# A change to a kernel

A Trainium2 kernel in raw Bass. Each change is traced through the code before it is run; then its result is given, and at the end why.

## The inputs

From the reference program:

~~~python
kernel_name = 'mk_metaformer_d1_conv_nhwc128_2ec4f1'
~~~

The reference program's inputs, by name, type and shape:

~~~text
x: float32 [4, 32, 128, 128]
L0_conv_key_w: float32 [1, 16, 16, 9, 2]
L0_conv_key_skip_w: float32 [1, 16]
L0_conv_key_skip_b: float32 [16]
L0_conv_query_w: float32 [1, 16, 16, 9, 2]
L0_conv_query_skip_w: float32 [1, 16]
L0_conv_query_skip_b: float32 [16]
L0_conv_value_w: float32 [1, 16, 16, 9, 2]
L0_conv_value_skip_w: float32 [1, 16]
L0_conv_value_skip_b: float32 [16]
L0_conv_proj_w: float32 [16, 1, 32, 17, 2]
L0_conv_proj_skip_w: float32 [16, 1]
L0_conv_proj_skip_b: float32 [1]
L0_conv_norm1_g: float32 [1]
L0_conv_norm1_b: float32 [1]
L0_conv_attn_norm_g: float32 [1]
L0_conv_attn_norm_b: float32 [1]
L0_conv_norm2_g: float32 [1]
L0_conv_norm2_b: float32 [1]
L0_conv_mixer_w1: float32 [1, 1, 32, 17, 2]
L0_conv_mixer_skip_w1: float32 [1, 1]
L0_conv_mixer_skip_b1: float32 [1]
L0_conv_mixer_norm_g1: float32 [1]
L0_conv_mixer_norm_b1: float32 [1]
L0_conv_mixer_w2: float32 [1, 1, 32, 17, 2]
L0_conv_mixer_skip_w2: float32 [1, 1]
L0_conv_mixer_skip_b2: float32 [1]
L0_conv_mixer_norm_g2: float32 [1]
L0_conv_mixer_norm_b2: float32 [1]
L0_conv_mixer_out_g: float32 [1]
L0_conv_mixer_out_b: float32 [1]
L0_ffn_W: float32 [128, 128]
L0_ffn_V: float32 [128, 128]
L0_ffn_gamma: float32 [128]
L0_ffn_beta: float32 [128]
~~~

## The kernel

This version passes the check below. Parts that the changes do not touch are left out, as marked.

~~~python
from contextlib import ExitStack
import numpy as np
import concourse.bass as bass
from concourse import mybir
F32 = mybir.dt.float32
I32 = mybir.dt.int32
ALU = mybir.AluOpType
ACT = mybir.ActivationFunctionType
AX = mybir.AxisListType
NT, H, W = 128, 128, 128
NB, TB = 4, 32
NH, HG = 16, 4
MH, MW = 32, 16
MODES = MW * 2 * MH
LH, LW = 16, 8
NF = 65
PIX = H * W
LN_C_EPS, EPS = 1e-6, 1e-5
XC = 8
XR = H // XC
LN_DVE, LN_POOL = 2, 4
KA_POOL = 20
G4 = NT // 4
P2_T = 12
LAG_P2, LAG_M2 = 6, 9
LAG_LN, LAG_TR, LAG_MV, LAG_W, LAG_WX, LAG_BN = 6, 7, 8, 9, 10, 11
STEPS, BURN = 16, 10
Q = H // STEPS
CHUNKS = TB * Q
GR, QG = 4, Q // 4
TOL = 1e-6
FUNCS = [("c", 0), ("c", 32)] + [("c", k) for k in range(1, 32)] + [("s", k) for k in range(1, 33)]
COS = {k: i for i, (f, k) in enumerate(FUNCS) if f == "c"}
SIN = {k: i for i, (f, k) in enumerate(FUNCS) if f == "s"}
SCALARS = ["norm1_g", "attn_norm_g", "attn_norm_b", "norm2_g", "norm2_b", "mixer_norm_g1",
           "mixer_norm_b1", "mixer_norm_g2", "mixer_out_g", "mixer_out_b", "mixer_skip_w1",
           "mixer_skip_b1", "mixer_skip_w2"]
ROW_AT = {n: (i, 1) for i, n in enumerate(SCALARS)}
for _i, _n in enumerate(["query_skip_w", "key_skip_w", "value_skip_w", "proj_skip_w"]):
    ROW_AT[_n] = (len(SCALARS) + NH * _i, NH)
ROW_W = len(SCALARS) + 4 * NH
ROW_AT["mixer_w1"] = (ROW_W, MH * 17 * 2)
ROW_AT["mixer_w2"] = (ROW_W + MH * 17 * 2, MH * 17 * 2)
ROW_N = ROW_W + 2 * MH * 17 * 2
def constants():
    n = np.arange(128)
    def func(f, k):
        a = 2 * np.pi * n * k / 128
        return np.cos(a) if f == "c" else np.sin(a)
    half = np.array([2 ** -0.5 if f == "c" and k in (0, 32) else 1 for f, k in FUNCS])
    basis = np.stack([func(f, k) for f, k in FUNCS], 1) / 128 * half
    g = np.zeros((128, 64))
    for k in range(32):
        g[:, k] = func("c", k) * (1 if k == 0 else 2 ** 0.5)
    for k in range(1, 32):
        g[:, 31 + k] = func("s", k) * 2 ** 0.5
    g = g * 8 / 128
    gram = g * 2 ** 0.5
    edge = np.zeros((128, 2, 64))
    for i, (f, k) in enumerate(FUNCS[:64]):
        edge[:, 0, i] = func(f, k) * half[i]
        edge[:, 1, i] = {"c": 1, "s": -1}[f] * func("s" if f == "c" else "c", k) * half[i]
    edge = edge.reshape(128, 128) / 128 * (8 / 128 * 2 ** 0.5)
    h = np.concatenate([np.arange(16), np.arange(-16, 0)])
# ... lines 65 to 74 left out
    for j in range(4):
        block[32 * j:32 * j + 16, 128 * j:128 * j + 128] = 2 * cw.T[1:17]
        block[32 * j + 16:32 * j + 32, 128 * j:128 * j + 128] = 2 * sw.T[1:17]
    at, out, x = {}, [], 0
    for name, p in (("ident", np.eye(128)), ("basis", basis), ("gram", gram), ("edge", edge),
                    ("row_modes", row_modes), ("col_modes", col_modes), ("basis17", basis17),
                    ("fr", fr), ("block", block), ("ones", np.ones((128, 128)))):
        at[name] = (x, p.shape[1])
        out.append(p)
        x += p.shape[1]
    return np.concatenate(out, 1).astype(np.float32), at
CONST, CONST_AT = constants()
def metaformer(nc, t, out):
# ... lines 88 to 91 left out
    with ctx:
        def sb(name, shape, dt=F32):
            return ctx.enter_context(nc.sbuf_tensor(name, shape, dt))
        def sem(name):
            return ctx.enter_context(nc.semaphore(name))
        PS = ctx.enter_context(nc.psum_tensor("PS", [128, 8, 512], F32))
        CST = sb("CST", [128, CONST.shape[1]])
        def const(name):
            a, n = CONST_AT[name]
            return CST[:, a:a + n]
        ident, basis, gram_fn, edge_fn = const("ident"), const("basis"), const("gram"), const("edge")
        row_modes, col_modes, basis17 = const("row_modes"), const("col_modes"), const("basis17")
# ... lines 104 to 107 left out
        SML = sb("SML", [128, 2624])
        FLAG = sb("FLAG", [1, 1], I32)
        def flat(a):
            n = 1
            for k in a.shape:
                n *= k
            names = "abcde"[:len(a.shape)]
            v = a.rearrange(" ".join(names) + " -> (" + " ".join(names) + ")") if len(names) > 1 else a
            return v.unsqueeze(0)
        x_t = BIG1[:, :].rearrange("t (h w) -> t h w", w=W)
        m1 = BIG1[:, :].rearrange("h (t w) -> h t w", w=W)
# ... lines 119 to 125 left out
        u_q = BIG2[:, 10240:12288].rearrange("m (n t) -> m n t", t=NT)
        scr = BIG2[:, 12288:12800].rearrange("t (n s) -> t n s", s=TB)
        prob = BIG2[:, 12800:13312].rearrange("t (n s) -> t n s", s=TB)
        stmp = BIG2[:, 13312:13824].rearrange("t (n s) -> t n s", s=TB)
        edge_t = BIG2[0:64, 14020:14148]
        g_s = BIG2[:, 14148:14276]
# ... lines 132 to 137 left out
        g_c = BIG2[:, 15204:15236]
        sel_x = BIG2[:, 15272:15784].rearrange("t (b p) -> t b p", b=NB)
        sel_w = BIG2[0:NH, 15784:16296].rearrange("n (g p) -> n g p", g=4)
        sq_dump = BIG2[:, 12288:13312]
# ... lines 142 to 160 left out
        PRM = BIG3[:, 12544:12544 + ROW_N]
# ... lines 162 to 169 left out
        def prod(n):
            hg, b = n // 4, n % 4
            v = BIG2[:, 4096 + 2048 * b:6144 + 2048 * b] if hg % 2 else (
                BIG2[:, 2048 * b:2048 * b + 2048] if b < 2 else BIG3[:, 4096 + 2048 * b:6144 + 2048 * b])
            return v.rearrange("p (a w v h) -> p a w v h", a=2, v=2, h=MH)
        zt = BIG3[0:64, 0:4096].rearrange("k (t p) -> k t p", p=32)
        ta1 = BIG3[:, 4096:8192].rearrange("k (g n) -> k g n", n=H)
# ... lines 177 to 189 left out
        wx = BIG3[:, :].rearrange("d (t h) -> d t h", h=H)
        y_s = BIG3[:, :].rearrange("d (q j t) -> d q j t", q=Q, t=NT)
        ts = SML[:, 0:1024]
        ln_w = SML[:, 0:1024].rearrange("w (k t h) -> w k t h", k=2, h=H)
# ... lines 194 to 199 left out
        w_t = SML[:, 1280:1408]
        v_t = SML[:, 1408:1536]
        sc = SML[:, 1536:1600]
        kap = SML[:, 1600:1728]
# ... lines 204 to 212 left out
        def s(name):
            if name not in scn:
                scn[name] = len(scn)
                assert len(scn) <= 64
            return sc[:, scn[name]:scn[name] + 1]
        def prm(name):
            a, n = ROW_AT[name]
            return PRM[:, a:a + n]
        def modes(a):
            return a.rearrange("t (w v h) -> t w v h", v=2, h=MH)
        z3_1 = BIG3[:, 4096:5632].rearrange("t (w k h) -> t w k h", k=3, h=MH)
        z3_2 = BIG3[:, 9216:10752].rearrange("t (w k h) -> t w k h", k=3, h=MH)
        sems = {}
        def S(name):
            if name not in sems:
                sems[name] = sem(name)
            return sems[name]
        def bank(k):
            return PS[:, k, :]
        cx_ps = PS[:, 0:2, :].rearrange("t a n -> t (a n)")
        y_ps = PS[:, 2:4, :].rearrange("t a n -> t (a n)")
# ... lines 234 to 237 left out
        def emptied(e, name, n):
            if (n + 1) // 2:
                e.wait_ge(S(name + "_act"), (n + 1) // 2)
            if n // 2:
                e.wait_ge(S(name + "_dve"), n // 2)
        def empty(e, name, n0, n1, move):
            act = e is scalar_engine
            for n in range(n0, n1):
                if (n % 2 == 0) == act:
                    e.wait_ge(S(name + "_filled"), n + 1)
                    move(e, n).then_inc(S(name + ("_act" if act else "_dve")), 1)
        def copy(e, o, i):
            return e.activation(o, i, ACT.Copy) if e is scalar_engine else e.tensor_copy(o, i)
        def move_col(e, n):
            return copy(e, x_w[:, 4 * n:4 * n + 4, :].rearrange("w h t -> w (h t)"), bank(n % 4))
        def move_p1(e, n):
            k = P1_N[n]
            return copy(e, p1[:, :, 7 * n:7 * n + k],
                        PS[:, n % 4, 0:NF * k].rearrange("h (t f) -> h f t", f=NF))
        def move_rx(e, n):
            return copy(e, rx[:, 4 * n:4 * n + 4, :].rearrange("f j t -> f (j t)"), bank(n % 4))
        def move_zt(base):
            return lambda e, n: copy(e, zt[:, :, 4 * n:4 * n + 4],
                                     PS[0:64, base + n % 4, :].rearrange("k (p t) -> k t p", p=4))
        def move_ta(ta, base):
            return lambda e, n: copy(e, ta[:, 4 * n:4 * n + 4, :].rearrange("k g n -> k (g n)"),
                                     bank(base + n % 4))
        def move_p2(e, n):
            k = P2_N[n]
            return copy(e, p2[:, :, P2_T * n:P2_T * n + k],
                        PS[:, 4 + n % 4, 0:33 * k].rearrange("w (t f) -> w f t", f=33))
        def empty_p2(e, i):
            g = i - LAG_M2
            if g >= 0 and (g % (P2_T // 4) == P2_T // 4 - 1 or g == G4 - 1):
                n = 4 * g // P2_T
                empty(e, "p2", n, n + 1, move_p2)
        def move_lnw(e, n):
            return copy(e, ln_w[:, n % 2, :, :].rearrange("w t h -> w (t h)"), bank(n % 2))
        def at(states, g, j):
            return states[:, QG * g:QG * g + QG, bass.ds(j, 1), :]
        def sums(g, dj):
            return PS[:, g + GR * dj, 0:QG * NT].rearrange("d (q j t) -> d q j t", q=QG, t=NT)
        def recur(e, sweep, starts=None, judge=None):
            sweep(1, 0, STEPS - BURN)
            if starts:
                starts(BURN + 1)
            sweep(BURN + 2, BURN, 0)
            done = BURN + 2 + STEPS
            if judge:
                judge(done)
            e.wait_ge(S("judged"), 1)
            again = e.value_load(FLAG[0:1, 0:1], min_val=0, max_val=1)
            with e.If(again > 0):
                with e.Fori(0, CHUNKS - 1) as i:
                    if starts:
                        starts(i * (STEPS + 1) + done)
                    sweep(i * (STEPS + 1) + (done + 1), i * STEPS + (BURN + STEPS), 0)
                e.wait_ge(S("state"), GR * (done + (STEPS + 1) * (CHUNKS - 1)))
            e.wait_ge(S("state"), GR * done)
        scalar_engine = nc.scalar
        small = ctx.enter_context(nc.allow_non_contiguous_dma("weights' columns"))
        block = ctx.enter_context(nc.Block())
        @block.sync
        def _(sp):
            sp.dma_start(ident, t["const"][:, 0:128]).then_inc(S("ident_in"), 16)
            for c in range(XC):
                rows = slice(XR * c, XR * c + XR)
                sp.dma_start(x_t[:, rows, :], x_tok[:, rows, :]).then_inc(S(f"x_in{c}"), 16)
            sp.dma_start(CST[:, 128:], t["const"][:, 128:]).then_inc(S("const_in"), 16)
            for name, (a, n) in ROW_AT.items():
                sp.dma_start(row1[:, a:a + n], flat(t[name])).then_inc(S("row_in"), 16)
            sp.dma_start(wcp[:, 0:1088], t["proj_w"].rearrange("n o h w v -> n (o h w v)")).then_inc(S("w_in"), 16)
            for name, a in (("value_w", 1088), ("key_w", 1376), ("query_w", 1664)):
                sp.dma_start(wcp[:, a:a + 288], t[name].rearrange("o n h w v -> n (o h w v)")).then_inc(S("w_in"), 16)
            sp.dma_start(wcp[:, 1952:1953], t["value_skip_w"].rearrange("o n -> n o")).then_inc(S("w_in"), 16)
            sp.dma_start(wcp[:, 1953:1954], t["proj_skip_w"]).then_inc(S("w_in"), 16)
            sp.dma_start(w_t, t["W"]).then_inc(S("w_in"), 16)
            sp.dma_start(v_t, t["V"]).then_inc(S("w_in"), 16)
            sp.dma_start(s("gamma"), t["gamma"].unsqueeze(1)).then_inc(S("w_in"), 16)
            sp.dma_start(s("beta"), t["beta"].unsqueeze(1)).then_inc(S("w_in"), 16)
            sp.wait_ge(S("y_filled"), 1)
            for g in range(G4):
                if g >= 3:
                    sp.wait_ge(S("xa"), g - 2)
                sp.dma_start(stage[:, g % 3, :, :],
                             x_row[:, 4 * g:4 * g + 4, :]).then_inc(S(f"stage_in{g % 3}"), 16)
# ... lines 324 to 328 left out
        SMALL_IN = 10
        @block.gpsimd
        def _(pool):
            seq = [0]
            def link(ins):
                seq[0] += 1
                ins.then_inc(S("pool_seq"), 1)
                pool.wait_ge(S("pool_seq"), seq[0])
# ... lines 337 to 349 left out
            def b(part, lo=None, w=MW):
                v = w_proj[:, :, 1:1 + w, part] if lo is None else w_proj[:, lo, 1:1 + w, part]
                return v.rearrange("n h w -> n w h")
            def a(part, k):
                return w_val[:, 8 * k:8 * k + 8, 1:9, part].rearrange("n h w -> n w h")
            for part in range(2):
                link(pool.tensor_scalar(wy[:, :, part, :], b(part), wv, None, ALU.mult))
            for k, lo in enumerate(lows):
                tk = tmp[:, 0:LW, 8 * k:8 * k + 8]
                for part, (p, q, op) in ((0, (0, 0, ALU.add)), (0, (1, 1, ALU.subtract)),
                                      (1, (0, 1, ALU.add)), (1, (1, 0, ALU.add))):
                    o = wy[:, 0:LW, part, lo]
# ... lines 362 to 370 left out
            for k in range(4):
                pool.tensor_copy(sel_x[:, k, :].rearrange("t (n s) -> t n s", n=HG),
                                 ident[:, TB * k:TB * k + TB].unsqueeze(1).to_broadcast([128, HG, TB]))
                last = pool.tensor_copy(sel_w[:, k, :].rearrange("m (n s) -> m n s", n=HG),
                                        ident[0:NH, HG * k:HG * k + HG].unsqueeze(2).to_broadcast([NH, HG, TB]))
            last.then_inc(S("wy"), 1)
            pool.wait_ge(S("m_low"), 1)
            mb = mqk[:, 1, :].unsqueeze(2).to_broadcast([128, NH, NT])
            xb = [xlow_t[:, k, :].unsqueeze(1).to_broadcast([128, NH, NT]) for k in range(2)]
            pool.tensor_tensor(u_p, mb, xb[1], ALU.mult).then_inc(S("u_prod"), 1)
            pool.tensor_tensor(u_q, mb, xb[0], ALU.mult).then_inc(S("u_prod"), 1)
# ... lines 382 to 393 left out
            for g in range(KA_POOL):
# ... lines 395 to 397 left out
                w = slice(4 * g, 4 * g + 4)
                pool.tensor_tensor(m1[:, :, w], a0[:, :, w], kap.unsqueeze(2).to_broadcast([128, NT, 4]),
                                   ALU.mult).then_inc(S("ka0"), 1)
            pool.wait_ge(S("ka0"), 32)
# ... lines 402 to 418 left out
        def _(pe):
            def mm(o, l, rhs, start=True, stop=True, **k):
                return pe.matmul(o, l, rhs, start=start, stop=stop, **k)
            def tr(o, i):
                n = i.partition_size() if callable(i.partition_size) else i.partition_size
                return pe.matmul(o, i, ident[0:n, 0:n], is_transpose=True, start=True, stop=True)
            def gram(n):
                emptied(pe, "col", n + 1)
                for h in range(4 * n, 4 * n + 4):
                    last = mm(PS[:, 7, 0:128], x_w[:, h, :], x_w[:, h, :], h == 0, h == H - 1)
                return last
            pe.wait_ge(S("ident_in"), 16)
            for c in range(XC):
# ... lines 432 to 456 left out
            tr(PS[:, 5, 0:128], w_t)
            tr(PS[:, 5, 128:256], v_t).then_inc(S("wt_filled"), 1)
            for n in range(28, 31):
                gram(n)
# ... lines 461 to 522 left out
            def attend(hg):
                for n in range(4 * hg, 4 * hg + 4):
                    pe.wait_ge(S("prod_dve"), n + 1)
                    pe.wait_ge(S("prod_pool"), n + 1)
                for a in range(2):
                    for k in range(2):
                        for b in range(NB):
                            tb = slice(TB * b, TB * b + TB)
                            rhs = prod(4 * hg + b)[:, a, 8 * k:8 * k + 8, :, :].rearrange("p w v h -> p (w v h)")
                            last = mm(PS[tb, 2 + k, :], prob_t[:, hg, tb], rhs, hg == 0 and a == 0,
                                      hg == 3 and a == 1, skip_group_check=True)
                return last
            pe.wait_ge(S("prob"), 1)
            for k in range(4):
# ... lines 537 to 604 left out
            for k, (bk, a) in X1_AT.items():
                n = 68 if 0 < k < 16 else 34
                o, fn = PS[:, bk, a:a + n], p2[:, k, :]
                cos = col_modes[:, 0:34].unsqueeze(1).to_broadcast([128, n // 34, 34])
                last = mm(o, fn, cos, True, k == 0)
                if k:
                    sin = col_modes[:, 34:102] if k < 16 else col_modes[:, 68:102]
                    last = mm(o, p2[:, 16 + k, :], sin, False, True)
            last.then_inc(S("x1_filled"), 1)
# ... lines 614 to 620 left out
            mm(PS[:, 3, 384:512], fr[0:64, :], z0t).then_inc(S("g0_filled"), 1)
            pe.wait_ge(S("z3_2"), 1)
            pe.wait_ge(S("g0"), 1)
            inverse(2, z3_2, ta2, 4, 0, None, None)
            emptied(pe, "ta2", 8)
            for i in range(G4 + LAG_W):
                if i < G4:
                    if i >= 4:
                        pe.wait_ge(S("x1"), i - 3)
                    mm(bank(4 + i % 4), ta2[:, i, :], block_w).then_inc(S("b2_filled"), 1)
                g = i - LAG_TR
                if 0 <= g < G4:
                    pe.wait_ge(S("ln2_act"), g + 1)
                    pe.wait_ge(S("ln2_dve"), g + 1)
                    pe.wait_ge(S("ln2_pool"), g + 1)
                    if g >= 2:
                        emptied(pe, "lnw", g - 1)
                    for j in range(4):
                        last = tr(PS[:, g % 2, 128 * j:128 * j + 128], m1[:, 4 * g + j, :])
                    last.then_inc(S("lnw_filled"), 1)
                g = i - LAG_W
                if g >= 0:
                    emptied(pe, "lnw", g + 1)
                    if g >= 2:
                        pe.wait_ge(S("wx"), g - 1)
                    mm(bank(2 + g % 2), w_t,
                       ln_w[:, g % 2, :, :].rearrange("w t h -> w (t h)")).then_inc(S("wx_filled"), 1)
            def sweep(p0, k0, j0):
                for dj in range(2):
                    for g in range(GR):
                        pe.wait_ge(S("state"), GR * (p0 + dj) + g + 1 - GR)
                        mm(sums(g, dj), v_t, at(y_s, g, (j0 + dj - 1) % STEPS)).then_inc(S("vy"), 1)
                with pe.Fori(1, (STEPS - j0) // 2) as i:
                    for dj in range(2):
                        for g in range(GR):
                            pe.wait_ge(S("state"), i * (2 * GR) + (GR * (p0 + dj) + g + 1 - GR))
                            mm(sums(g, dj), v_t, at(y_s, g, i * 2 + (j0 + dj - 1))).then_inc(S("vy"), 1)
            def judge(p):
                pe.wait_ge(S("gap"), 1)
                tr(PS[0:1, 0, 0:128], s("gap")).then_inc(S("gap_filled"), 1)
            recur(pe, sweep, None, judge)
            for g in range(G4):
                if g >= 8:
                    pe.wait_ge(S("result"), g - 7)
                for j in range(4):
                    last = tr(PS[:, g % 8, 128 * j:128 * j + 128],
                              y_s[:, :, :, 4 * g + j].rearrange("d q j -> d (q j)"))
                last.then_inc(S("yt_filled"), 1)
        @block.scalar
        def _(act):
            roots = [0]
            def root(o, i):
                roots[0] += 1
                act.wait_ge(S("root_of"), roots[0])
                act.activation(o, i, ACT.Sqrt).then_inc(S("root"), 1)
            def move_prm(k):
                a, b = 512 * k, min(512 * k + 512, ROW_N)
                act.wait_ge(S("prm_filled"), k + 1)
                act.activation(PRM[:, a:b], PS[:, 4 + k % 3, 0:b - a], ACT.Copy).then_inc(S("prm"), 1)
            for c in range(XC):
                root(ln_r[:, XR * c:XR * c + XR], ln_tmp[:, c % 2, :])
                if c:
                    empty(act, "col", 4 * c - 4, 4 * c, move_col)
# ... lines 684 to 695 left out
            act.activation(w_t, PS[:, 5, 0:128], ACT.Copy)
            act.activation(v_t, PS[:, 5, 128:256], ACT.Copy).then_inc(S("wt"), 1)
            root(s("s1"), s("rt"))
            act.wait_ge(S("s1"), 1)
# ... lines 700 to 739 left out
            def skip_path(g):
                for n in range(4 * g, 4 * g + 4):
                    last = act.activation(m1[:, n, :], m1[:, n, :], ACT.Identity,
                                          scale=bet[:, n:n + 1], bias=g0[:, n:n + 1])
                last.then_inc(S("bm1"), 1)
# ... lines 745 to 752 left out
                    c = i // 4 - 1
                    root(ln_r[:, XR * c:XR * c + XR], ln_tmp[:, c % 2, :])
                if 4 <= i < G4:
                    skip_path(i)
                g = i - LAG_LN
                if 0 <= g < G4:
                    act.wait_ge(S("ln2_coef"), g // 4 + 1)
                    for n in range(4 * g + 1, 4 * g + 3):
                        last = act.activation(m1[:, n, :], a0[:, n, :], ACT.Identity,
                                              scale=ln_r[:, n:n + 1], bias=ln_b[:, n:n + 1])
                    last.then_inc(S("ln2_act"), 1)
                g = i - LAG_MV
                if 0 <= g < G4 and g % 2 == 0:
                    if g >= 2:
                        act.wait_ge(S("wx_filled"), g - 1)
                    empty(act, "lnw", g, g + 1, move_lnw)
                g = i - LAG_WX
                if g >= 0:
                    act.wait_ge(S("wx_filled"), g + 1)
                    act.activation(wx[:, 4 * g:4 * g + 4, :].rearrange("d t h -> d (t h)"),
                                   bank(2 + g % 2), ACT.Copy).then_inc(S("wx"), 1)
            root(s("bs"), s("rt"))
            act.wait_ge(S("bn_ab"), 1)
            act.wait_ge(S("bn"), G4)
            for q in range(Q // 2):
                act.activation(z_s[:, q, :, :], wx[:, :, STEPS * q:STEPS * q + STEPS].rearrange("d t j -> d j t"),
                               ACT.Identity, scale=s("bs"), bias=s("bb")).then_inc(S("z_act"), 1)
            def sweep(p0, k0, j0):
                if j0:
                    act.wait_ge(S("z_act"), Q // 2)
                    act.wait_ge(S("z_dve"), Q // 2)
                for dj in range(2):
                    for g in range(GR):
                        act.wait_ge(S("z_sum"), GR * (k0 + dj) + g + 1)
                        act.activation(at(y_s, g, j0 + dj), sums(g, dj), ACT.Sigmoid).then_inc(S("state"), 1)
                with act.Fori(1, (STEPS - j0) // 2) as i:
                    for dj in range(2):
                        for g in range(GR):
                            act.wait_ge(S("z_sum"), i * (2 * GR) + (GR * (k0 + dj) + g + 1))
                            act.activation(at(y_s, g, i * 2 + (j0 + dj)), sums(g, dj),
                                           ACT.Sigmoid).then_inc(S("state"), 1)
            recur(act, sweep)
        @block.vector
        def _(dve):
            seq = [0]
            def link(ins):
                seq[0] += 1
                ins.then_inc(S("dve_seq"), 1)
                dve.wait_ge(S("dve_seq"), seq[0])
            TT, TS, STT = dve.tensor_tensor, dve.tensor_scalar, dve.scalar_tensor_tensor
            roots = [0]
            def inv_root(o, i, eps, times=None):
                roots[0] += 1
                TS(s("rt"), i, eps, None, ALU.add).then_inc(S("root_of"), 1)
                dve.wait_ge(S("root"), roots[0])
                link(dve.reciprocal(o, o))
                if times is not None:
                    link(TT(o, o, times, ALU.mult))
            def ln_rows(c, src, n0, n1):
                for row in range(n0, n1):
                    last = dve.bn_stats(ln_st[:, c % 2, row, :], src[:, XR * c + row, :])
                return last
            def ln_moments(c, src, n0, eps, keep):
                st = ln_st[:, c % 2]
                link(ln_rows(c, src, n0, XR))
                d, m, dd, v = ln_tmp[:, 4, :], ln_tmp[:, 2 + c % 2, :], ln_tmp[:, 5, :], ln_tmp[:, 6, :]
                TT(m, st[:, :, 1], st[:, :, 4], ALU.add)
                TT(v, st[:, :, 2], st[:, :, 5], ALU.add)
                link(TT(d, st[:, :, 1], st[:, :, 4], ALU.subtract))
                TS(v, v, 1.0 / W, None, ALU.mult)
                link(STT(dd, d, 0.25, d, ALU.mult, ALU.mult))
                keep = keep[:, XR * c:XR * c + XR] if keep is not None else d
                link(TT(keep, dd, v, ALU.add))
                TS(ln_tmp[:, c % 2, :], keep, eps, None, ALU.add).then_inc(S("root_of"), 1)
            def ln_coefs(c, done):
                roots[0] += 1
                dve.wait_ge(S("root"), roots[0])
                rs, b = ln_r[:, XR * c:XR * c + XR], ln_b[:, XR * c:XR * c + XR]
                link(dve.reciprocal(rs, rs))
                STT(b, ln_tmp[:, 2 + c % 2, :], -0.5, rs, ALU.mult, ALU.mult).then_inc(S(done), 1)
                dve.wait_ge(S(done), c + 1)
            dve.wait_ge(S("x_in0"), 16)
            ln_moments(0, x_t, 0, LN_C_EPS, row_var)
# ... lines 836 to 860 left out
            link(TT(aqk[:, 2, :], aqk[:, 2, :], wk, ALU.add))
            for part, (p, q, op) in enumerate((((0, 2), (1, 3), ALU.add), ((0, 3), (1, 2), ALU.subtract))):
                link(TT(mqk[:, part, :], aqk[:, p[0], :], aqk[:, p[1], :], ALU.mult))
                link(TT(mqt, aqk[:, q[0], :], aqk[:, q[1], :], ALU.mult))
                link(TT(mqk[:, part, :], mqk[:, part, :], mqt, op))
            link(TT(mqk[:, 0, :], mqk[:, 0, :], wqk, ALU.subtract))
            link(TS(mqk[:, :, :], mqk[:, :, :], 128.0, None, ALU.mult))
            emptied(dve, "col", 32)
# ... lines 869 to 873 left out
            link(last)
            TT(edge_x[:, 0, :], row_sum[:, 0, :], row_sum[:, 2, :], ALU.subtract)
            TT(edge_x[:, 1, :], row_sum[:, 1, :], row_sum[:, 3, :], ALU.subtract).then_inc(S("edge_x"), 1)
            empty(dve, "p1", 16, len(P1_N), move_p1)
            dve.wait_ge(S("modes_filled"), 1)
# ... lines 879 to 890 left out
            dve.wait_ge(S("m_low"), 1)
            mb = mqk[:, 0, :].unsqueeze(2).to_broadcast([128, NH, NT])
            xb = [xlow_t[:, k, :].unsqueeze(1).to_broadcast([128, NH, NT]) for k in range(2)]
            TT(u_re, mb, xb[0], ALU.mult)
            link(TT(u_im, mb, xb[1], ALU.mult))
            dve.wait_ge(S("g_filled"), 1)
            TS(g_s, PS[:, 7, 0:NT], s("s1"), None, ALU.mult).then_inc(S("g_s"), 1)
            dve.wait_ge(S("u_prod"), 1)
            TT(u_re, u_re, u_p, ALU.subtract)
            dve.wait_ge(S("u_prod"), 2)
            TT(u_im, u_im, u_q, ALU.add).then_inc(S("u"), 1)
            dve.wait_ge(S("g_t_filled"), 1)
            dve.memset(cbd, 0.0)
            for b in range(NB):
                tb = slice(TB * b, TB * b + TB)
                last = TS(g_c[tb, :], PS[tb, 6, 384 + TB * b:384 + TB * b + TB], sc[tb, scn["s1"]:scn["s1"] + 1],
                          None, ALU.mult)
            link(last)
            link(TT(stmp, wqk.unsqueeze(2).to_broadcast([128, NH, TB]),
                    g_c.unsqueeze(1).to_broadcast([128, NH, TB]), ALU.mult))
            dve.wait_ge(S("s_filled"), 1)
            link(TT(scr, stmp, PS[:, 5, :].rearrange("t (n s) -> t n s", s=TB), ALU.add))
            link(dve.tensor_reduce(smax, scr, AX.X, ALU.max))
            TT(scr, scr, smax.unsqueeze(2).to_broadcast([128, NH, TB]), ALU.subtract).then_inc(S("s_shift"), 1)
            dve.wait_ge(S("s_exp"), 1)
            link(dve.tensor_reduce(ssum, prob, AX.X, ALU.add))
            link(dve.reciprocal(ssum, ssum))
            TT(prob, prob, ssum.unsqueeze(2).to_broadcast([128, NH, TB]), ALU.mult).then_inc(S("prob"), 1)
            dve.wait_ge(S("prob"), 1)
            def products(hg):
                if hg >= 2:
                    dve.wait_ge(S("prod_used"), hg - 1)
                for b in range(NB):
                    o = prod(4 * hg + b)
                    TT(o[:, 0], xrep[:, b], wr[:, hg, :, 0:1, :].to_broadcast([128, MW, 2, MH]), ALU.mult)
                    STT(o[:, 1, :, 0, :], xrep[:, b, :, 1, :], -1.0, wr[:, hg, :, 1, :],
                        ALU.mult, ALU.mult).then_inc(S("prod_dve"), 1)
# ... lines 928 to 989 left out
            for g in range(KA_POOL, 32):
                dve.wait_ge(S("a0"), g + 1)
                w = slice(4 * g, 4 * g + 4)
                TT(m1[:, :, w], a0[:, :, w], kap.unsqueeze(2).to_broadcast([128, NT, 4]),
                   ALU.mult).then_inc(S("ka0"), 1)
            empty(dve, "zt1", 0, 8, move_zt(0))
# ... lines 996 to 1013 left out
            dve.wait_ge(S("x1_filled"), 1)
            for bk, k0, n in ((0, 1, 7), (1, 8, 7), (2, 15, 1)):
                v = PS[:, bk, 0:68 * n].rearrange("t (k s w) -> t s k w", s=2, w=34)
                dve.tensor_copy(x1m[:, k0:k0 + n].rearrange("t h v w -> t h (v w)"), v[:, 0])
                dve.tensor_copy(x1m[:, 32 - k0:32 - k0 - n:-1].rearrange("t h v w -> t h (v w)"), v[:, 1])
            dve.tensor_copy(x1m[:, 0].rearrange("t v w -> t (v w)"), PS[:, 2, 68:102])
            last = dve.tensor_copy(x1m[:, 16].rearrange("t v w -> t (v w)"), PS[:, 2, 102:136])
# ... lines 1021 to 1025 left out
            link(TT(z2t[:, :, 1, :], x1m[:, :, 1, :], w2[:, 0], ALU.mult))
            TT(z2[:, :, 0, :], z2[:, :, 0, :], z2t[:, :, 0, :], ALU.subtract)
            TT(z2[:, :, 1, :], z2[:, :, 1, :], z2t[:, :, 1, :], ALU.add).then_inc(S("z2"), 1)
            dve.wait_ge(S("z2"), 1)
            gg = z2g
            TT(gg[:, 0:15], z2[:, 1:16, 0, 0], z2[:, 31:16:-1, 0, 0], ALU.add)
            TT(gg[:, 15:30], z2[:, 1:16, 1, 0], z2[:, 31:16:-1, 1, 0], ALU.subtract)
            link(dve.tensor_copy(gg[:, 30:32], z2[:, 16, :, 0]))
            link(TT(gg, gg, gg, ALU.mult))
# ... lines 1035 to 1047 left out
            dve.wait_ge(S("sq_filled"), 1)
            link(STT(s("vm1"), PS[:, 3, 0:1], 1.0 / PIX, s("m1sq"), ALU.mult, ALU.subtract))
            k2 = prm("mixer_skip_w2")
            link(TT(s("x0"), s("r2"), s("v2"), ALU.mult))
# ... lines 1052 to 1064 left out
            link(TS(z0.rearrange("t (v h) -> t v h", v=2)[:, 1, :], z2[:, :, 1, 0], s("alpha"), None, ALU.mult))
            TT(z0[:, 0:1], s("cb"), s("x1"), ALU.subtract).then_inc(S("z0"), 1)
            for part in range(2):
                last = STT(z3_2[:, :, 1 + part, :], z2[:, :, part, 1:17].rearrange("t h w -> t w h"), s("alpha"),
# ... lines 1069 to 1079 left out
            for i in range(G4 + LAG_BN):
                g = i - 1
                if 0 <= g < G4:
                    v = a0[:, 4 * g:4 * g + 4, :].rearrange("h t w -> h (t w)")
                    dve.wait_ge(S("xm"), g + 1)
                    dve.wait_ge(S("b2_filled"), g + 1)
                    TT(v, v, bank(4 + g % 4), ALU.add).then_inc(S("x1"), 1)
                    dve.wait_ge(S("x1"), g + 1)
                    if g % 4 == 3:
                        ln_moments(g // 4, a0, 12, EPS, None)
                    else:
                        ln_rows(g // 4, a0, 4 * (g % 4), 4 * (g % 4) + 4)
                g = i - LAG_LN
                if 0 <= g < G4:
                    TS(m1[:, 4 * g, :], a0[:, 4 * g, :], ln_r[:, 4 * g:4 * g + 1], ln_b[:, 4 * g:4 * g + 1],
                       ALU.mult, ALU.add).then_inc(S("ln2_dve"), 1)
                g = i - LAG_MV
                if 0 <= g < G4 and g % 2 == 1:
                    if g >= 2:
                        dve.wait_ge(S("wx_filled"), g - 1)
                    empty(dve, "lnw", g, g + 1, move_lnw)
                g = i - LAG_BN
                if g >= 0:
                    dve.wait_ge(S("wx"), g + 1)
                    dve.bn_stats(bn_st[:, g, :],
                                 wx[:, 4 * g:4 * g + 4, :].rearrange("d t h -> d (t h)")).then_inc(S("bn"), 1)
                if i % 4 == 1 and 0 <= i // 4 - 1 < XC:
                    ln_coefs(i // 4 - 1, "ln2_coef")
            dve.wait_ge(S("bn"), G4)
            link(dve.bn_aggr(sc[:, 60:62], bn_st.rearrange("d g c -> d (g c)")))
            inv_root(s("bs"), sc[:, 61:62], EPS, s("gamma"))
            link(TT(s("x0"), sc[:, 60:61], s("bs"), ALU.mult))
            TT(s("bb"), s("beta"), s("x0"), ALU.subtract).then_inc(S("bn_ab"), 1)
            dve.wait_ge(S("bn_ab"), 1)
            dve.wait_ge(S("wx"), G4)
            for q in range(Q // 2, Q):
                TS(z_s[:, q, :, :], wx[:, :, STEPS * q:STEPS * q + STEPS].rearrange("d t j -> d j t"),
                   s("bs"), s("bb"), ALU.mult, ALU.add).then_inc(S("z_dve"), 1)
            def shifted(o, last):
                dve.tensor_copy(o[:, 1:Q, :], last[:, 0:Q - 1, :])
                link(dve.tensor_copy(o[:, 0, 1:NT], last[:, Q - 1, 0:NT - 1]))
                link(dve.memset(o[:, 0, 0:NT:TB], 0.0))
            def sweep(p0, k0, j0):
                if j0:
                    dve.wait_ge(S("z_act"), Q // 2)
                    dve.wait_ge(S("z_dve"), Q // 2)
                    dve.memset(y_s[:, :, j0 - 1, :], 0.0).then_inc(S("state"), GR)
                for dj in range(2):
                    for g in range(GR):
                        dve.wait_ge(S("vy"), GR * (k0 + dj) + g + 1)
                        TT(sums(g, dj), sums(g, dj), at(z_s, g, j0 + dj), ALU.add).then_inc(S("z_sum"), 1)
                with dve.Fori(1, (STEPS - j0) // 2) as i:
                    for dj in range(2):
                        for g in range(GR):
                            dve.wait_ge(S("vy"), i * (2 * GR) + (GR * (k0 + dj) + g + 1))
                            TT(sums(g, dj), sums(g, dj), at(z_s, g, i * 2 + (j0 + dj)),
                               ALU.add).then_inc(S("z_sum"), 1)
            def starts(p):
                dve.wait_ge(S("state"), GR * p)
                shifted(start_a, y_s[:, :, STEPS - 1, :])
                dve.tensor_copy(y_s[:, :, STEPS - 1, :], start_a).then_inc(S("state"), GR)
            def judge(p):
                dve.wait_ge(S("state"), GR * p)
                shifted(start_b, y_s[:, :, STEPS - 1, :])
                link(TT(start_b, start_b, start_a, ALU.subtract))
                link(TT(start_b, start_b, start_b, ALU.mult))
                dve.tensor_reduce(s("gap"), start_b, AX.XY, ALU.max).then_inc(S("gap"), 1)
                dve.wait_ge(S("gap_filled"), 1)
                link(dve.tensor_reduce(sc[0:1, 63:64], PS[0:1, 0, 0:NT], AX.X, ALU.max))
                link(TS(sc[0:1, 63:64], sc[0:1, 63:64], TOL * TOL, None, ALU.is_le))
                TS(FLAG[0:1, 0:1], sc[0:1, 63:64], -1.0, 1.0, ALU.mult, ALU.add).then_inc(S("judged"), 1)
            recur(dve, sweep, starts, judge)
            for g in range(G4):
                dve.wait_ge(S("yt_filled"), g + 1)
                v = a0[:, 4 * g:4 * g + 4, :].rearrange("h t w -> h (t w)")
                TT(v, v, bank(g % 8), ALU.add).then_inc(S("result"), 1)
_NAMES = ["x", "L0_conv_key_w", "L0_conv_key_skip_w", "L0_conv_query_w", "L0_conv_query_skip_w",
          "L0_conv_value_w", "L0_conv_value_skip_w", "L0_conv_proj_w", "L0_conv_proj_skip_w",
          "L0_conv_norm1_g", "L0_conv_attn_norm_g", "L0_conv_attn_norm_b", "L0_conv_norm2_g",
          "L0_conv_norm2_b", "L0_conv_mixer_w1", "L0_conv_mixer_skip_w1", "L0_conv_mixer_skip_b1",
          "L0_conv_mixer_norm_g1", "L0_conv_mixer_norm_b1", "L0_conv_mixer_w2",
          "L0_conv_mixer_skip_w2", "L0_conv_mixer_norm_g2", "L0_conv_mixer_out_g",
          "L0_conv_mixer_out_b", "L0_ffn_W", "L0_ffn_V", "L0_ffn_gamma", "L0_ffn_beta"]
def kernel(**inputs):
    import concourse.bacc as bacc
    from concourse.bass_utils import run_bass_kernel_spmd as run
    nc = bacc.Bacc("TRN2", target_bir_lowering=False, num_devices=1)
    arrays, tensors = {}, {}
    for name in _NAMES + ["const"]:
        a = np.ascontiguousarray(CONST if name == "const" else inputs[name])
        arrays[f"in_{name}"] = a
        tensors[name.replace("L0_conv_", "").replace("L0_ffn_", "")] = nc.dram_tensor(
            f"in_{name}", a.shape, mybir.dt.from_np(a.dtype), kind="ExternalInput").ap()
    out = nc.dram_tensor("out_x", inputs["x"].shape, F32, kind="ExternalOutput").ap()
    metaformer(nc, tensors, out)
    r = run(nc, [arrays], core_ids=[0])
    return r.results[0]["out_x"]
~~~

## The check

Each version is built for the chip and then run in the instruction-level simulator with its race detector on. The run must end, and the outputs must be finite and agree with the reference within bounds. A version can fail by a data race, a semaphore race, a deadlock, NaN or inf, wrong values, a read of memory that it has not written, or a refusal by the build. The simulator fills memory that was never written with NaN and refuses most reads of bytes that still belong to an earlier tile. The race detector takes semaphore waits and drains, with what follows from them, as order. Queue order serves between TensorE's matmuls and transposes, except in the row-tile case below; on another engine it does not order a compute instruction's write after an earlier compute instruction's read, whatever the distance. It also counts as data races, when nothing orders them, two engines on one PSUM bank and 32-partition quadrant, reads included; two matmuls from different row tiles of one tiling mode into one bank and quadrant; and two Pool instructions in which different Q7 cores both read or both write the same 16 partitions, the cores being counted from each operand's start partition. A wait on an engine's compute instruction covers its earlier compute instructions. Most reads of SBUF or PSUM bytes last written under another tensor's name are refused, padding included.

## Change 1, to the kernel above

~~~diff
--- before.py
+++ after.py
@@ -27,7 +27,7 @@
 STEPS, BURN = 16, 10
 Q = H // STEPS
 CHUNKS = TB * Q
-GR, QG = 4, Q // 4
+GR = NB
 TOL = 1e-6
 FUNCS = [("c", 0), ("c", 32)] + [("c", k) for k in range(1, 32)] + [("s", k) for k in range(1, 33)]
 COS = {k: i for i, (f, k) in enumerate(FUNCS) if f == "c"}
@@ -274,26 +274,28 @@
         def move_lnw(e, n):
             return copy(e, ln_w[:, n % 2, :, :].rearrange("w t h -> w (t h)"), bank(n % 2))
         def at(states, g, j):
-            return states[:, QG * g:QG * g + QG, bass.ds(j, 1), :]
+            return states[:, :, bass.ds(j, 1), TB * g:TB * g + TB]
+        def start(g):
+            return start_a[:, :, TB * g:TB * g + TB].unsqueeze(2)
         def sums(g, dj):
-            return PS[:, g + GR * dj, 0:QG * NT].rearrange("d (q j t) -> d q j t", q=QG, t=NT)
+            return PS[:, g + GR * dj, 0:Q * TB].rearrange("d (q j t) -> d q j t", q=Q, t=TB)
         def recur(e, sweep, starts=None, judge=None):
-            sweep(1, 0, STEPS - BURN)
+            sweep(0, 0, STEPS - BURN)
             if starts:
-                starts(BURN + 1)
-            sweep(BURN + 2, BURN, 0)
-            done = BURN + 2 + STEPS
+                starts(BURN)
+            sweep(1, BURN, 0)
+            rounds = BURN + STEPS
             if judge:
-                judge(done)
+                judge(rounds)
             e.wait_ge(S("judged"), 1)
             again = e.value_load(FLAG[0:1, 0:1], min_val=0, max_val=1)
             with e.If(again > 0):
                 with e.Fori(0, CHUNKS - 1) as i:
                     if starts:
-                        starts(i * (STEPS + 1) + done)
-                    sweep(i * (STEPS + 1) + (done + 1), i * STEPS + (BURN + STEPS), 0)
-                e.wait_ge(S("state"), GR * (done + (STEPS + 1) * (CHUNKS - 1)))
-            e.wait_ge(S("state"), GR * done)
+                        starts(i * STEPS + rounds)
+                    sweep(i + 2, i * STEPS + rounds, 0)
+                e.wait_ge(S("state"), GR * (rounds + STEPS * (CHUNKS - 1)))
+            e.wait_ge(S("state"), GR * rounds)
         scalar_engine = nc.scalar
         small = ctx.enter_context(nc.allow_non_contiguous_dma("weights' columns"))
         block = ctx.enter_context(nc.Block())
@@ -645,15 +647,18 @@
                         pe.wait_ge(S("wx"), g - 1)
                     mm(bank(2 + g % 2), w_t,
                        ln_w[:, g % 2, :, :].rearrange("w t h -> w (t h)")).then_inc(S("wx_filled"), 1)
-            def sweep(p0, k0, j0):
+            def sweep(n, k0, j0):
                 for dj in range(2):
                     for g in range(GR):
-                        pe.wait_ge(S("state"), GR * (p0 + dj) + g + 1 - GR)
-                        mm(sums(g, dj), v_t, at(y_s, g, (j0 + dj - 1) % STEPS)).then_inc(S("vy"), 1)
+                        if dj:
+                            pe.wait_ge(S("state"), GR * k0 + g + 1)
+                        else:
+                            pe.wait_ge(S("start"), n * GR + (g + 1))
+                        mm(sums(g, dj), v_t, at(y_s, g, j0) if dj else start(g)).then_inc(S("vy"), 1)
                 with pe.Fori(1, (STEPS - j0) // 2) as i:
                     for dj in range(2):
                         for g in range(GR):
-                            pe.wait_ge(S("state"), i * (2 * GR) + (GR * (p0 + dj) + g + 1 - GR))
+                            pe.wait_ge(S("state"), i * (2 * GR) + (GR * (k0 + dj) + g + 1 - GR))
                             mm(sums(g, dj), v_t, at(y_s, g, i * 2 + (j0 + dj - 1))).then_inc(S("vy"), 1)
             def judge(p):
                 pe.wait_ge(S("gap"), 1)
@@ -777,7 +782,7 @@
             for q in range(Q // 2):
                 act.activation(z_s[:, q, :, :], wx[:, :, STEPS * q:STEPS * q + STEPS].rearrange("d t j -> d j t"),
                                ACT.Identity, scale=s("bs"), bias=s("bb")).then_inc(S("z_act"), 1)
-            def sweep(p0, k0, j0):
+            def sweep(n, k0, j0):
                 if j0:
                     act.wait_ge(S("z_act"), Q // 2)
                     act.wait_ge(S("z_dve"), Q // 2)
@@ -1105,6 +1110,8 @@
                                  wx[:, 4 * g:4 * g + 4, :].rearrange("d t h -> d (t h)")).then_inc(S("bn"), 1)
                 if i % 4 == 1 and 0 <= i // 4 - 1 < XC:
                     ln_coefs(i // 4 - 1, "ln2_coef")
+            dve.memset(start_a, 0.0).then_inc(S("start"), GR)
+            dve.memset(start_b[:, 0, 0:NT:TB], 0.0)
             dve.wait_ge(S("bn"), G4)
             link(dve.bn_aggr(sc[:, 60:62], bn_st.rearrange("d g c -> d (g c)")))
             inv_root(s("bs"), sc[:, 61:62], EPS, s("gamma"))
@@ -1115,15 +1122,10 @@
             for q in range(Q // 2, Q):
                 TS(z_s[:, q, :, :], wx[:, :, STEPS * q:STEPS * q + STEPS].rearrange("d t j -> d j t"),
                    s("bs"), s("bb"), ALU.mult, ALU.add).then_inc(S("z_dve"), 1)
-            def shifted(o, last):
-                dve.tensor_copy(o[:, 1:Q, :], last[:, 0:Q - 1, :])
-                link(dve.tensor_copy(o[:, 0, 1:NT], last[:, Q - 1, 0:NT - 1]))
-                link(dve.memset(o[:, 0, 0:NT:TB], 0.0))
-            def sweep(p0, k0, j0):
+            def sweep(n, k0, j0):
                 if j0:
                     dve.wait_ge(S("z_act"), Q // 2)
                     dve.wait_ge(S("z_dve"), Q // 2)
-                    dve.memset(y_s[:, :, j0 - 1, :], 0.0).then_inc(S("state"), GR)
                 for dj in range(2):
                     for g in range(GR):
                         dve.wait_ge(S("vy"), GR * (k0 + dj) + g + 1)
@@ -1134,14 +1136,22 @@
                             dve.wait_ge(S("vy"), i * (2 * GR) + (GR * (k0 + dj) + g + 1))
                             TT(sums(g, dj), sums(g, dj), at(z_s, g, i * 2 + (j0 + dj)),
                                ALU.add).then_inc(S("z_sum"), 1)
-            def starts(p):
-                dve.wait_ge(S("state"), GR * p)
-                shifted(start_a, y_s[:, :, STEPS - 1, :])
-                dve.tensor_copy(y_s[:, :, STEPS - 1, :], start_a).then_inc(S("state"), GR)
-            def judge(p):
-                dve.wait_ge(S("state"), GR * p)
-                shifted(start_b, y_s[:, :, STEPS - 1, :])
-                link(TT(start_b, start_b, start_a, ALU.subtract))
+            def starts(k):
+                for g in range(GR):
+                    dve.wait_ge(S("state"), k * GR + (g + 1 - GR))
+                    a, b = TB * g, TB * g + TB
+                    last = y_s[:, :, STEPS - 1, a:b]
+                    dve.tensor_copy(start_a[:, 1:Q, a:b], last[:, 0:Q - 1, :])
+                    dve.tensor_copy(start_a[:, 0, a + 1:b], last[:, Q - 1, 0:TB - 1]).then_inc(S("start"), 1)
+            def judge(k):
+                for g in range(GR):
+                    dve.wait_ge(S("state"), k * GR + (g + 1 - GR))
+                    a, b = TB * g, TB * g + TB
+                    last = y_s[:, :, STEPS - 1, a:b]
+                    TT(start_b[:, 1:Q, a:b], last[:, 0:Q - 1, :], start_a[:, 1:Q, a:b], ALU.subtract)
+                    end = TT(start_b[:, 0, a + 1:b], last[:, Q - 1, 0:TB - 1], start_a[:, 0, a + 1:b],
+                             ALU.subtract)
+                link(end)
                 link(TT(start_b, start_b, start_b, ALU.mult))
                 dve.tensor_reduce(s("gap"), start_b, AX.XY, ALU.max).then_inc(S("gap"), 1)
                 dve.wait_ge(S("gap_filled"), 1)
~~~

### Trace

1. Hunks in order.
- `GR = NB` (4); `QG` is removed.
- `at` takes all q and 32 tokens. `start(g)` is a new view of `start_a`. `sums` keeps bank `g + GR*dj` and 256 columns.
- `recur` counts rounds: `sweep(0,0,6)`, `starts(10)`, `sweep(1,10,0)`, `judge(26)`, then loop trips of 16 rounds.
- PE `sweep` waits on new semaphore `start` for dj=0 of its opening rounds, on `state` otherwise.
- ACT `sweep` has a renamed argument only.
- DVE gains memsets of `start_a` (+4 on `start`) and of `start_b[:, 0, 0:NT:TB]`. It loses `shifted`, the `y_s` memset and the copy to `y_s` slot 15. `starts` and `judge` go per group.

2. Shapes. Q=8 and TB=32. `at` gives [128, 8, 1, 32]. `start_a[:, :, 32g:32g+32].unsqueeze(2)` gives [128, 8, 1, 32], and `sums` splits 256 columns with q=8, t=32, so j=1. All three agree. Each output is 1 KiB inside one 2 KiB bank. No printed use of `QG` remains. The keyword `start` in `mm` is local to `mm`, so `start(g)` in PE's `sweep` reaches the outer function.

3. Does the first sweep begin on defined, ordered data? PE waits `start >= g+1`, and `dve.memset(start_a, 0.0).then_inc(S("start"), GR)` gives 4. The result is V·0, as the old zero in slot 5 gave. PE then writes banks 0..3 earlier than before. Their last users are the `lnw` moves (banks 0, 1) and ACT's `wx` copies (banks 2, 3). DVE's last loop trip has g=31 and waits `wx >= 32`, which follows `wx_filled` 32 and both `lnw` moves. The memset comes after that wait, so PE inherits it through `start`.

4. Round counts, first sweep (k0=0, j0=6).
- ACT round 0, group g: `z_sum >= g+1`; it writes slot 6 and `state` becomes g+1.
- PE dj=1: `state >= g+1`; it reads `at(y_s, g, 6)`, the slot just written, and writes bank 4+g. The last earlier reader there was DVE's `x1` addition, long covered.
- Loop i=1, dj=0: `state >= 8+g+1-4 = 5+g`, which is round 1 of group g; it reads slot 2+6-1=7 and overwrites bank g, whose round 0 reader was state g+1.
- Middle, i=3, dj=1: `state >= 24+4+g+1-4 = 25+g`, round 6; the slot is 12 = 6+6.
- Last, i=4, dj=1: `state >= 33+g`, round 8, slot 14; ACT then writes slot 15 and `state` ends at 40.

5. Does `starts(10)` read finished states? It waits `state >= 40+g-3 = 37+g`, which is round 9 of group g, in slot 15. Chunk q takes chunk q-1 at the same token, and chunk 0 takes chunk 7 at the previous token. Tokens 0, 32, 64 and 96 keep the memset zero, since the copy covers only `a + 1:b`. That equals the old shift with its boundary zeros, and no group reads another's tokens. Only the second copy increments `start`, but a wait on it covers the first copy.

6. Write after read on `start_a`: PE read group g in round 0. The state wait 37+g follows `z_sum`, `vy` and therefore that matmul, so the order closes without relying on DVE queue order. The memset before the copy is ordered by the same chain.

7. Second sweep (k0=10, n=1). PE waits `start >= 4+g+1`; the total after the four groups is 8. Bank g was last read in round 8 (state 33+g), implied by 37+g. dj=1 waits `state >= 41+g`, round 10, slot 0. The last trip is i=7, dj=1: `56+44+g-3 = 97+g`, which is round 24, slot 14. ACT writes slot 15 in round 25, giving `state` 104. DVE's earlier reads of slot 15 precede the `z_sum` increments on which ACT waits. Slots 0..15 are all refreshed for the final transposes.

8. Can it deadlock? DVE in `starts` waits for ACT round 9, whose `z_sum` DVE has already produced. PE meanwhile waits on `start`, which DVE gives without needing PE's next step. No cycle. `state` now has ACT as its only producer and `start` only DVE, so no wait has rival increments.

9. Removed DVE memset of `y_s`: nothing now reads slot 5 in the first sweep. `y_s` shares BIG3 with `wx`. The first overwrite is ACT's sigmoid, behind `z_act` 4 and `z_dve` 4 (Q//2), which cover the reads of `wx`; `bn_stats` lies earlier on DVE.

10. `judge(26)`: `state >= 101+g`, round 25. The differences fill rows 1..7 and row 0 except 0, 32, 64, 96, which the early memset fills. The reduction therefore reads no unwritten element. `link(end)` covers all eight TTs before squaring, and the squares keep zeros at zero. `start_a` was written by DVE, but the chain `start`, `vy`, `z_sum`, `state` orders that write before the read. PE's transpose to bank 0 comes after `gap`, hence after every sigmoid.

11. Conditional loop. Trip 0: `starts(26)` waits 101+g, and `sweep(2, 26, 0)` waits `start >= 9+g`, total 12 after it. Trip i waits `start >= 4(i+2)+g+1`, and the total is 4(i+3). The final wait is 4·(26+16·255) = 16424, which equals the increments. The last `judge` reads of `start_a` are linked before these writes.

12. Do the early memsets hit live bytes? The definitions of `start_a`, `start_b` and `bn_st` are left out. The memset of all 1024 columns of `start_a` stands before `bn_aggr` reads `bn_st`; an overlap would spoil the statistics. `ln_w` occupies SML 0:1024 while `bn_st` is filled, so `start_a` over `ln_w` would be safe: its readers are finished by `wx` 32. The other memset touches only four columns of `start_b`. The printed lines show no overlap; this stays open.

13. Weighing: no printed line yields a fault. The riskiest new access is PE's read of `start(g)` against DVE's rewrite, closed by `dve.wait_ge(S("state"), k * GR + (g + 1 - GR))` and PE's wait on `start`. The remaining doubt is where the early memset lands. The forecast is a pass.

Verdict before the run: it passes the check (chance of passing: 80 in 100).

### Result

The version passed the check.

## Why change 1 passed

A near version failed with a semaphore race:

~~~text
SemaphoreRace: DVE (I-5793) waits for semaphore $219 state >= 42, which can be met by Activation (I-3888) (incremented it to 42) and also by DVE (I-5791) (incremented it to 44): on hardware the wait may pass after either.
~~~

From that version to this one (the hunks that bear on the fault; 3 others are left out):

~~~diff
--- before.py
+++ after.py
@@ -281,11 +281,11 @@
             return PS[:, g + GR * dj, 0:Q * TB].rearrange("d (q j t) -> d q j t", q=Q, t=TB)
         def recur(e, sweep, starts=None, judge=None):
-            sweep(1, 0, STEPS - BURN)
+            sweep(0, 0, STEPS - BURN)
             if starts:
-                starts(BURN + 1)
-            sweep(BURN + 2, BURN, 0)
-            done = BURN + 2 + STEPS
+                starts(BURN)
+            sweep(1, BURN, 0)
+            rounds = BURN + STEPS
             if judge:
-                judge(done)
+                judge(rounds)
             e.wait_ge(S("judged"), 1)
             again = e.value_load(FLAG[0:1, 0:1], min_val=0, max_val=1)
@@ -648,13 +648,16 @@
                     mm(bank(2 + g % 2), w_t,
                        ln_w[:, g % 2, :, :].rearrange("w t h -> w (t h)")).then_inc(S("wx_filled"), 1)
-            def sweep(p0, k0, j0):
+            def sweep(n, k0, j0):
                 for dj in range(2):
                     for g in range(GR):
-                        pe.wait_ge(S("state"), GR * (p0 + dj) + g + 1 - GR)
+                        if dj:
+                            pe.wait_ge(S("state"), GR * k0 + g + 1)
+                        else:
+                            pe.wait_ge(S("start"), n * GR + (g + 1))
                         mm(sums(g, dj), v_t, at(y_s, g, j0) if dj else start(g)).then_inc(S("vy"), 1)
                 with pe.Fori(1, (STEPS - j0) // 2) as i:
                     for dj in range(2):
                         for g in range(GR):
-                            pe.wait_ge(S("state"), i * (2 * GR) + (GR * (p0 + dj) + g + 1 - GR))
+                            pe.wait_ge(S("state"), i * (2 * GR) + (GR * (k0 + dj) + g + 1 - GR))
                             mm(sums(g, dj), v_t, at(y_s, g, i * 2 + (j0 + dj - 1))).then_inc(S("vy"), 1)
             def judge(p):
@@ -1108,5 +1111,5 @@
                 if i % 4 == 1 and 0 <= i // 4 - 1 < XC:
                     ln_coefs(i // 4 - 1, "ln2_coef")
-            dve.memset(start_a, 0.0).then_inc(S("state"), GR)
+            dve.memset(start_a, 0.0).then_inc(S("start"), GR)
             dve.memset(start_b[:, 0, 0:NT:TB], 0.0)
             dve.wait_ge(S("bn"), G4)
@@ -1134,14 +1137,14 @@
                             TT(sums(g, dj), sums(g, dj), at(z_s, g, i * 2 + (j0 + dj)),
                                ALU.add).then_inc(S("z_sum"), 1)
-            def starts(p):
+            def starts(k):
                 for g in range(GR):
-                    dve.wait_ge(S("state"), GR * (p - 1) + g + 1)
+                    dve.wait_ge(S("state"), k * GR + (g + 1 - GR))
                     a, b = TB * g, TB * g + TB
                     last = y_s[:, :, STEPS - 1, a:b]
                     dve.tensor_copy(start_a[:, 1:Q, a:b], last[:, 0:Q - 1, :])
-                    dve.tensor_copy(start_a[:, 0, a + 1:b], last[:, Q - 1, 0:TB - 1]).then_inc(S("state"), 1)
-            def judge(p):
+                    dve.tensor_copy(start_a[:, 0, a + 1:b], last[:, Q - 1, 0:TB - 1]).then_inc(S("start"), 1)
+            def judge(k):
                 for g in range(GR):
-                    dve.wait_ge(S("state"), GR * (p - 1) + g + 1)
+                    dve.wait_ge(S("state"), k * GR + (g + 1 - GR))
                     a, b = TB * g, TB * g + TB
                     last = y_s[:, :, STEPS - 1, a:b]
~~~

`starts` is where it could most easily break: DVE must read slot 15 of group g only after ACT has written it. The deciding rule, behind the message, is that an increment which a wait does not count, and which could meet the wait in place of one that it does count, must be ordered after that wait or after the increments which it does count.

In the near version `dve.memset(start_a, 0.0).then_inc(S("state"), GR)` put `state` at 4, and ten rounds of ACT took it towards 44. `starts(BURN + 1)` waited for 41+g, yet each group's copy also ended in `.then_inc(S("state"), 1)`. After group 0, the level 41 (the memset's 4 and 37 from ACT) plus DVE's one made 42, the level DVE awaits for group 1, with group 1's sigmoid possibly unfinished. The message names that wait, `state >= 42`, met by Activation (to 42) or by DVE (to 44). DVE's I-5791 is likely group 0's copy and I-5793 group 1's wait.

Here the copies and the memset increment `start`, so ACT alone raises `state`. The wait `k * GR + (g + 1 - GR)` is 37+g, which only round 9 of group g can reach. PE's first matmuls of a sweep wait on `start`, `n * GR + (g + 1)`, which DVE alone raises. In the kernel before the change, DVE also incremented `state`, but only by GR at once: in the memset of `y_s`, before ACT's first sigmoid, and in `starts`, after waiting for all of `GR * p`. So no such mixture arose.

The trace in hindsight. The forecast was right. Step 8 decided it: "`state` now has ACT as its only producer and `start` only DVE, so no wait has rival increments", which is exactly what the near version lacked. Steps 4, 5, 7 and 11 supply the levels; recounted, 37+g, 41+g, 97+g, 104 and 16424 hold. Step 12 rested on left-out definitions of `start_a`, `start_b` and `bn_st`; the pass settles, for the simulator, that the early memsets spoil nothing the check sees. The chip was not run.

To carry over. When a wait on a whole round is split into waits per group, check whether the waiting engine also increments the same semaphore between those waits; if it does, and that increment is not ordered after the other engine's increments which the later wait counts, it can stand in for one of them.
